# A change to a kernel

A Trainium2 kernel in raw Bass. Each change is traced through the code before it is run; then its result is given, and at the end why.

## The inputs

The reference program's inputs, by name, type and shape:

~~~text
x: float32 [8, 1024, 512]
cond_1024: float32 [8, 512]
L0_cond_Wqkv: float32 [512, 1536]
L0_cond_bqkv: float32 [1536]
L0_cond_Wproj: float32 [512, 512]
L0_cond_bproj: float32 [512]
L0_cond_W1: float32 [512, 2048]
L0_cond_b1: float32 [2048]
L0_cond_W2: float32 [2048, 512]
L0_cond_b2: float32 [512]
L0_cond_Wt: float32 [512, 3072]
L0_cond_bt: float32 [3072]
L0_cond_g1: float32 [512]
L0_cond_be1: float32 [512]
L0_cond_g2: float32 [512]
L0_cond_be2: float32 [512]
L1_cond_w_proj: float32 [1024, 512]
L1_cond_b_proj: float32 [1024]
L1_cond_rms_weight: float32 [512]
~~~

## The kernel

This version passes the check below. Parts that the changes do not touch are left out, as marked.

~~~python
import numpy as np
from contextlib import ExitStack
import concourse.bass as bass
from concourse import mybir
def build_block(nc, t, out):
    fp32 = mybir.dt.float32
    fp32r = mybir.dt.float32r
    ALU = mybir.AluOpType
    ACT = mybir.ActivationFunctionType
    AX = mybir.AxisListType
    B, L, D = t["x"].shape
    P = 128
    H, HD = 16, 32
# ... lines 14 to 16 left out
    CH = 512
    NCH = L // CH
    TT = CH // P
    NG = H * HD // P
    GH = P // HD
    KT = L // P
    LN_EPS, RMS_EPS, Q_EPS = 1e-5, 1e-6, 1e-5
    SCALE = float(HD) ** -0.5
    ROUND = 12582912.0
    NC = B * NCH
    RAW = 3 * D // 2
    WR = t["w_proj"].shape[0] // P
    BT, GAMMA, BETA, BQK, B1 = 0, (24, 32), (28, 36), 40, 48
    GATE1, GATE1_BIAS, GATE2, GATE2_BIAS, RMS_SCALE, RMS_SHIFT = range(6)
    PARTS = 3 * HD
    ROWS = PARTS + 2
    NU = B * NG * NCH
# ... lines 34 to 47 stand in the diff
    NPC = KM // HB
    TR, SIDE, MM = (0, 1), 2, (3, 4, 5, 6, 7)
    SMAX, ST, PV_BANK, DEN_BANK = (0, 1, 2), (3, 4, 5), 6, 7
    ACC, TR2, UP = (0, 1, 2, 3), (4, 5), (6, 7)
    whole = ExitStack()
    with whole:
        def sem(name):
            return whole.enter_context(nc.semaphore(name))
        def sems(name, n):
            return [sem(f"{name}{i}") for i in range(n)]
        ALIGN = 32
        holes = [[(nc.sbuf_base + ALIGN - 1) // ALIGN * ALIGN, nc.sbuf_top // ALIGN * ALIGN]]
        class Region:
            def __init__(self, top=False):
                self.spans, self.top = [], top
            def __call__(self, name, shape, dt=fp32):
# ... lines 64 to 72 left out
                self.spans.append((at, at + size))
                return nc.alloc_sbuf_tensor_at(name, shape, dt, offset=at)
            def close(self):
                cuts = sorted([list(x) for x in self.spans] + [x for x in holes if x[0] < x[1]])
                holes[:] = []
                for lo, hi in cuts:
                    if holes and holes[-1][1] == lo:
                        holes[-1][1] = hi
                    else:
                        holes.append([lo, hi])
# ... lines 83 to 93 left out
        h_full = [s1(f"h_full{i}", [P, CH]) for i in range(2)]
        hT = [(s1(f"hT_hi{i}", [P, KD, CH], fp32r), s1(f"hT_lo{i}", [P, KD, CH], fp32r))
              for i in range(2)]
        qk_out = [s1(f"qk_out{i}", [P, 2, CH], fp32r) for i in range(3)]
# ... lines 98 to 117 left out
        cq = sq("cq", [B, D])
        cq_tmp = sq("cq_tmp", [B, D])
        cqT = sq("cqT", [P, KD, B])
        small = sq("small", [P, 16])
        ones_sq = sq("ones_sq", [P, P])
        out_bias = sq("out_bias", [B, 3, D])
        emb = sq("emb", [B, 2, D])
        sq.close()
        early = Region(top=True)
        wproj_region = Region(top=True)
        k_stack = [early("k_stack0", [ROWS, GH, L], fp32r)]
        q_stack = [None, early("q_stack1", [ROWS, GH, CH], fp32r)]
        v_group = [early("v_group0", [P, KT, P])]
        q_stack[0] = early("q_stack0", [ROWS, GH, CH], fp32r)
        max_part = early("max_part", [P, N_MAX])
# ... lines 133 to 139 stand in the diff
        s2 = Region()
        project_region = Region(top=True)
# ... lines 142 to 149 stand in the diff
        gated = [project_region(f"gated{i}", [P, D]) for i in range(2)]
        gates = [s2("gates_other", [P, D]), project_region("gates_last", [P, D])]
        den_turned = project_region("den_turned", [P, CH])
        den_inv = project_region("den_inv", [P, CH // HD])
        weighted = [project_region(f"weighted{i}", [P, CH]) for i in range(2)]
        last = Region(top=True)
        gate1_bias = last("gate1_bias", [P, D])
        s2.close()
        early.close()
        s3 = Region()
        w_raw_region = Region(top=True)
        w_raw = [w_raw_region(f"w_raw{i}", [P, HB * D]) for i in range(3)]
        x1 = [last("x1_0", [P, TT, D])]
        xn_mlp = last("xn2", [P, TT, D])
        w1_hi, w1_lo, w2_hi, w2_lo = [], [], [], []
        def piece_buffers(count):
            for n in range(len(w1_hi), len(w1_hi) + count):
                w1_hi.append(s3(f"w1_hi{n}", [P, KD, HB * P], fp32r))
                w1_lo.append(s3(f"w1_lo{n}", [P, KD, HB * P], fp32r))
                w2_hi.append(s3(f"w2_hi{n}", [P, HB, D], fp32r))
                w2_lo.append(s3(f"w2_lo{n}", [P, HB, D], fp32r))
        piece_buffers(NPC // 2)
        h_hi = s3("h2_hi", [P, KD, CH], fp32r)
        h_lo = s3("h2_lo", [P, KD, CH], fp32r)
        g_full = [s3(f"g_full{i}", [P, CH]) for i in range(2)]
        work = [s3(f"work{i}", [P, CH]) for i in range(2)]
        g_parts = [s3(f"g_parts{i}", [P, 2, CH], fp32r) for i in range(3)]
# ... lines 177 to 185 left out
        x1.append(s3("x1_1", [P, TT, D]))
        y_out = [s3(f"y_out{i}", [P, D]) for i in range(2)]
        psum = whole.enter_context(nc.psum_tensor("psum", [P, 8, 512], fp32))
# ... lines 189 to 201 left out
        act_wprojhi, dve_wprojlo = sem("act_wprojhi"), sem("dve_wprojlo")
        a_cond, a_vec, a_bv, a_wtg = sem("a_cond"), sem("a_vec"), sem("a_bv"), sem("a_wt_gate")
        a_wt, a_wraw, a_x = sems("a_wt", 2), sems("a_wraw", KD), sems("a_x", 2)
        a_qk, a_v = sems("a_qk", 3), sems("a_v", 3)
        a_rowb, a_rows, a_wp, a_cq, a_ob = (sem("a_row_bias"), sem("a_rows"), sem("a_wp"),
                                            sem("a_cq"), sem("a_out_bias"))
        a_wproj = sem("a_wproj")
        pe_smax, dve_smax, dve_gather = sem("pe_smax"), sem("dve_smax"), sem("dve_gather")
        dve_neghi = sem("dve_neghi")
        pe_st, act_exp, pe_pv, act_weighted = (sem("pe_st"), sem("act_exp"), sem("pe_pv"),
                                               sem("act_weighted"))
        pool_sum, pe_den, dve_turned, dve_recip, dve_spread, dve_attn = (
            sem("pool_sum"), sem("pe_den"), sem("dve_turned"), sem("dve_recip"),
            sem("dve_spread"), sem("dve_attn"))
        act_ahi, pool_alo, pe_proj2, dve_gated = (sem("act_ahi"), sem("pool_alo"),
# ... lines 217 to 222 stand in the diff
        dve_norm2, act_sqrt2, dve_xn2 = sem("dve_norm2"), sem("act_sqrt2"), sem("dve_xn2")
        pe_tr2, dve_full2, act_h2, dve_lo2 = (sem("pe_tr2"), sem("dve_full2"), sem("act_h2"),
                                              sem("dve_lo2"))
        pe_up, act_g, act_ghi, dve_glo, pe_down = (sem("pe_up"), sem("act_g"), sem("act_ghi"),
                                                   sem("dve_glo"), sem("pe_down"))
        dve_y2, dve_x2, act_sq, dve_rms, act_rms = (sem("dve_y2"), sem("dve_x2"), sem("act_sq"),
                                                    sem("dve_rms"), sem("act_rms"))
        dve_out, pool_out, pool_bias = sem("dve_out"), sem("pool_out"), sem("pool_bias")
        def side_step(c, j):
# ... lines 232 to 239 stand in the diff
            sp.dma_start(cond[:, :], t["cond"]).then_inc(a_cond, 16)
            sp.dma_start(x_bufs[0][:, :, :], x_chunk(0)).then_inc(a_x[0], 16)
            for name, at, n in (("bt", 0, 24), ("g1", 24, 4), ("be1", 28, 4), ("g2", 32, 4),
                                ("be2", 36, 4), ("bqkv", 40, 8), ("b1", 48, KM)):
                sp.dma_start(vec_rows[at:at + n, :],
                             t[name][0:n * P].rearrange("(n p) -> n p", p=P)).then_inc(a_vec, 16)
            wt_view = t["Wt"].rearrange("(k p) n -> p k n", p=P)
            sp.dma_start(wt[0][:, :, 0:2 * D], wt_view[:, :, 0:2 * D]).then_inc(a_wt[0], 16)
            for k in range(KD):
                sp.dma_start(wqkv_raw[k][:, :],
                             t["Wqkv"][k * P:(k + 1) * P, 0:RAW]).then_inc(a_wraw[k], 16)
            for k in range(KD):
                sp.wait_ge(act_wsplit, k + 1)
                sp.wait_ge(pool_wsplit, k + 1)
                sp.dma_start(wqkv_raw[k][:, :],
# ... lines 255 to 261 left out
            for c in range(NC):
                b, half = divmod(c, NCH)
# ... lines 264 to 267 left out
                for j in range(2 * KD):
# ... lines 269 to 271 left out
                    sp.dma_start(
                        qk_dram[b, :, j * P:(j + 1) * P, half * CH:(half + 1) * CH]
# ... lines 274 to 278 left out
                for i in range(TT):
                    n = c * TT + i
                    at = half * CH + i * P
# ... lines 282 to 284 left out
        def x_chunk(c):
            b, half = divmod(c, NCH)
            return t["x"][b, half * CH:(half + 1) * CH, :].rearrange("(t p) d -> p t d", p=P)
# ... lines 288 to 312 left out
                sp.wait_ge(dve_rows, 7)
                sp.dma_start(rows_dram[4:6, :, :].rearrange("n b d -> b n d"),
                             emb[:, :, :]).then_inc(a_rows, 16)
        def sp_early_load(sp, j):
            if j == 0:
                sp.wait_ge(a_rows, 48)
                for i in range(3):
                    sp.wait_ge(a_qk[i], 16 * ((2 * 2 * KD + 2 - i) // 3))
                load_keys(sp, 0)
            elif j == 1:
                load_q(sp, 0)
            elif j == 2:
                load_q(sp, 1)
            elif j == 3:
                for i in range(3):
# ... lines 328 to 334 stand in the diff
            at = D + g * P
            for n, part in enumerate((0, 1, 0)):
                sp.dma_start(
                    k_stack[G % 2][n * HD:(n + 1) * HD, :, :].bitcast(fp32),
                    qk_dram[b, part, at:at + P, :].rearrange("(h d) t -> d h t", h=GH)
                ).then_inc(a_k[G % 2], 16)
        def load_values(sp, G):
            b, g = divmod(G, NG)
            sp.dma_start(v_group[G % 2][:, :, :],
                         v_dram[b, :, g * P:(g + 1) * P].rearrange("(k p) f -> p k f", p=P)
                         ).then_inc(a_vg[G % 2], 16)
        def load_q(sp, u):
            G, h = divmod(u, NCH)
            b, g = divmod(G, NG)
            for n, part in enumerate((0, 0, 1)):
                sp.dma_start(
                    q_stack[u % 3][n * HD:(n + 1) * HD, :, :].bitcast(fp32),
                    qk_dram[b, part, g * P:(g + 1) * P, h * CH:(h + 1) * CH]
                    .rearrange("(h d) t -> d h t", h=GH)).then_inc(a_q[u % 3], 16)
        def send_max(sp, u):
            sp.wait_ge(dve_neghi, u + 1)
            sp.wait_ge(dve_smax, ring_of_send(u) + 1)
            if u >= 3:
                sp.wait_ge(pe_st, (u - 2) * 32)
            for n, m in enumerate((negmax_hi, negmax_lo)):
                sp.dma_start(q_stack[u % 3][PARTS + n:PARTS + n + 1, :, :].bitcast(fp32),
                             m[:, :].bitcast(fp32)).then_inc(a_m[u % 3], 16)
# ... lines 362 to 368 stand in the diff
                if between:
                    between()
                pe.matmul(dst, lh, rh, start=n == 0, stop=False)
                pe.matmul(dst, lh, rl, start=False, stop=False)
                last = pe.matmul(dst, ll, rh, start=False, stop=n == len(terms) - 1)
            return last
        def pe_setup_part(pe):
            pe.wait_ge(act_silu, 1)
            pe.wait_ge(pool_const, 2)
            for k in range(KD):
                i = pe.transpose(psum[:, MM[0], k * B:(k + 1) * B], silu[:, k * P:(k + 1) * P],
                                 ident[0:B, 0:B])
            i.then_inc(pe_setup, 1)
            pe.wait_ge(a_vec, 7 * 16)
            pe.transpose(psum[:, MM[1], 0:64], vec_rows[:, :],
# ... lines 384 to 448 left out
        def pe_maximum(pe, at):
            u, n = divmod(at.n, N_MAX)
# ... lines 451 to 454 left out
            h, rest = divmod(n, TT * NCH)
            i, kh = divmod(rest, NCH)
# ... lines 457 to 461 left out
            pe.matmul(psum[:, SMAX[at.turn % 3], :], q_stack[u % 3][0:PARTS, h, i * P:(i + 1) * P],
                      k_stack[G % 2][0:PARTS, h, kh * CH:(kh + 1) * CH], start=True,
                      stop=True).then_inc(pe_smax, 1)
            at.turn += 1
        def pe_send_max(pe, at, u):
            pe.wait_ge(dve_smax, at.turn - 2)
            pe.wait_ge(dve_gather, u + 1)
            pe.transpose(psum[0:GH * TT, SMAX[at.turn % 3], 0:P], max_q[:, :],
                         ident[:, :]).then_inc(pe_smax, 1)
            at.turn += 1
        def pe_stage1(pe, at):
# ... lines 473 to 477 left out
            def early():
                if at.n < N_MAX + LEAD:
                    pe_maximum(pe, at)
            for c in range(NC):
# ... lines 482 to 486 left out
                for j in range(3 * KD):
# ... lines 488 to 509 left out
                    three_pass(pe, psum[:, MM[n % 5], :], terms,
                               early if last else None).then_inc(pe_proj1, 1)
                    if KD <= j < 2 * KD and not last:
                        pe_features(pe, c + 1, j - KD)
                    if j < 2 * KD:
                        pe_side_work(pe, side_step(c, j))
        def act_stage1(act):
            act.wait_ge(a_cond, 16)
            act.activation(silu[:, :], cond[:, :], ACT.Silu).then_inc(act_silu, 1)
            act_sqrt(act, 0)
            act_split_wqkv(act, 0)
            for f in range(KD):
                act_feature(act, 0, f)
            act_split_wqkv(act, 1)
            for c in range(NC):
                last = c == NC - 1
# ... lines 526 to 532 stand in the diff
                    act.wait_ge(pe_proj1, c * 12 + j + 1)
                    if n == 0:
                        act.wait_ge(dve_setup, 2)
                    if n >= 3:
                        act.wait_ge(a_qk[n % 3], 16 * (n // 3))
                    act.activation(qk_out[n % 3][:, 0, :], psum[:, MM[(c * 12 + j) % 5], :],
                                   ACT.Identity,
                                   bias=cols[:, BQK + j:BQK + j + 1]).then_inc(act_qk, 1)
                    if j == 1 and not last:
                        act_sqrt(act, c + 1)
                    if j >= KD and not last:
                        act_feature(act, c + 1, j - KD)
                    k = side_step(c, j)
                    if k is not None and 15 <= k <= 36 and k % 3 == 0:
                        r = k // 3 - 5
# ... lines 548 to 566 left out
        def dve_normalise(dve, c):
# ... lines 568 to 579 left out
            dve.tensor_scalar(inv_std[:, :], moments[:, :, 1], LN_EPS, None,
                              ALU.add).then_inc(dve_norm1, 1)
# ... lines 582 to 590 left out
        def dve_norm_vectors(dve, half):
# ... lines 592 to 599 left out
            dve.tensor_tensor(shift, view[:, 0, :, :], col(bt_at), ALU.add)
            dve.scalar_tensor_tensor(scale, view[:, 1, :, :], 1.0, col(bt_at + KD), ALU.add,
                                     ALU.add).then_inc(side_free, 1)
# ... lines 603 to 606 left out
            dve.tensor_tensor(shift, shift, tmp[:, :, :], ALU.add).then_inc(dve_ln, 1)
            dve.tensor_tensor(scale, scale, col(GAMMA[half]), ALU.mult).then_inc(dve_ln, 1)
        def dve_feature(dve, c, f):
# ... lines 610 to 617 left out
            dve.tensor_scalar(h_full[n % 2][:, :], psum[:, TR[n % 2], :],
                              ln_scale[:, 0, f, b:b + 1], ln_shift[:, 0, f, b:b + 1], ALU.mult,
                              ALU.add).then_inc(dve_full, 1)
# ... lines 621 to 628 left out
        def dve_side_work(dve, k):
            if k == 1:
                dve_norm_vectors(dve, 1)
            elif k in (2, 3):
# ... lines 633 to 637 left out
                dve.tensor_tensor(rows[:, 0, :], psum[0:B, SIDE, :], row_bias[:, 0, :],
                                  ALU.add).then_inc(side_free, 1)
# ... lines 640 to 642 left out
            elif k in (5, 6, 7, 8):
# ... lines 644 to 648 left out
                for r in (2 * (k - 5), 2 * (k - 5) + 1):
                    dve.tensor_reduce(small[:, 8 + r:9 + r], wp[:, r, :], axis=AX.X, op=ALU.add,
# ... lines 651 to 664 left out
            elif k is not None and 12 <= k <= 33 and k % 3 == 0:
# ... lines 666 to 669 left out
                dve.tensor_scalar(o[:, :], i, small[:, 2:3], ROUND, ALU.mult,
                                  ALU.add).then_inc(dve_side, 1)
# ... lines 672 to 680 left out
                dve.tensor_tensor(i, i, o[:, :], ALU.add).then_inc(dve_side, 1)
            elif k == 36:
# ... lines 683 to 696 left out
                dve.tensor_scalar(cq_tmp[:, :], cq[:, :], small[0:B, 7:8], ROUND, ALU.mult,
                                  ALU.add).then_inc(dve_side, 1)
# ... lines 699 to 708 left out
                dve.tensor_tensor(cq[:, :], cq[:, :], cq_tmp[:, :],
                                  ALU.add).then_inc(dve_side, 1)
# ... lines 711 to 714 left out
            elif k == 40:
                dve.wait_ge(a_ob, 48)
                for n in range(2):
                    dve.wait_ge(pe_side, 15 + n)
                    dve.tensor_tensor(emb[:, n, :], psum[0:B, SIDE, :], out_bias[:, n, :],
                                      ALU.add).then_inc(side_free, 1)
                dve.wait_ge(side_free, 16)
                dve.scalar_tensor_tensor(emb[:, 0, :], emb[:, 0, :], 1.0, out_bias[:, 2, :],
                                         ALU.add, ALU.mult).then_inc(dve_rows, 3)
        def dve_maximum(dve, at):
            u, n = divmod(at.n, N_MAX)
# ... lines 726 to 734 left out
            if n == N_MAX - 1:
# ... lines 736 to 741 left out
        def dve_send_max(dve, at, u):
# ... lines 743 to 746 left out
            dve.tensor_scalar(negmax_hi[:, :], psum[0:GH * TT, bank, 0:P], -1.0, None,
                              ALU.mult).then_inc(dve_neghi, 1)
            dve.wait_ge(dve_neghi, u + 1)
            dve.scalar_tensor_tensor(negmax_lo[:, :], psum[0:GH * TT, bank, 0:P], -1.0,
# ... lines 751 to 753 left out
        def dve_stage1(dve, at):
# ... lines 755 to 757 left out
            dve.wait_ge(pe_setup, 2)
            dve.tensor_copy(cols[:, :], psum[:, MM[1], 0:64]).then_inc(dve_setup, 1)
            dve_normalise(dve, 0)
            dve_norm_vectors(dve, 0)
            for f in range(KD):
                dve_feature(dve, 0, f)
                if f:
                    dve_feature_lo(dve, 0, f - 1)
            dve_feature_lo(dve, 0, KD - 1)
            def early(count):
                for _ in range(count):
                    if at.n < N_MAX + LEAD:
                        dve_maximum(dve, at)
            for c in range(NC):
                last = c == NC - 1
# ... lines 773 to 779 stand in the diff
                    n = c * 2 * KD + j
                    if last:
                        early(KD)
                    dve.wait_ge(act_qk, n + 1)
                    if n >= 3:
                        dve.wait_ge(a_qk[n % 3], 16 * (n // 3))
                    o = qk_out[n % 3]
                    dve.scalar_tensor_tensor(o[:, 1, :], psum[:, MM[(c * 12 + j) % 5], :],
                                             cols[:, BQK + j:BQK + j + 1],
                                             o[:, 0, :].bitcast(fp32), ALU.add,
                                             ALU.subtract).then_inc(dve_evict1, 1)
                    if j == 1 and not last:
                        dve_normalise(dve, c + 1)
                    if j >= KD and not last:
                        dve_feature(dve, c + 1, j - KD)
# ... lines 795 to 798 left out
                for i in range(TT):
                    n = c * TT + i
                    if last:
                        early(KD)
# ... lines 803 to 807 left out
                    dve.tensor_tensor(v_out[n % 3][:, :], psum[:, MM[(c * 12 + 8 + i) % 5], :],
                                      bv[:, :], ALU.add).then_inc(dve_evict1, 1)
# ... lines 810 to 831 left out
        def sp_attention(sp):
# ... lines 833 to 838 left out
            for u in range(NU):
                G, half = divmod(u, NCH)
# ... lines 841 to 856 left out
                for what in ORDER:
                    if what == "!" and u + 1 < NU:
                        send_max(sp, u + 1)
                    elif what == "V":
                        values += 1
                        if values == PV_LAG and half == 0 and G + 1 < NGRP:
                            if u:
                                sp.wait_ge(pe_pv, KT * u)
# ... lines 865 to 872 left out
        def store_gated(sp, n):
            b, i = divmod(n, KT)
# ... lines 875 to 877 left out
        def pe_score(pe, u, kt, h):
            G = u // NCH
            n = (u * KT + kt) * GH + h
            if kt == 0 and h == 0:
                pe.wait_ge(a_m[u % 3], 32 * (u // 3 + 1))
                pe.wait_ge(pool_ones, min(G, 1) + 1)
            if n >= 3:
                pe.wait_ge(act_exp, n - 2)
            pe.matmul(psum[:, ST[n % 3], :], k_stack[G % 2][0:ROWS, h, kt * P:(kt + 1) * P],
                      q_stack[u % 3][0:ROWS, h, :], start=True, stop=True).then_inc(pe_st, 1)
        def pe_values(pe, u, kt):
            G = u // NCH
            pe.wait_ge(act_exp, (u * KT + kt + 1) * GH)
            if kt == 0:
                pe.wait_ge(a_vg[G % 2], 16 * (G // 2 + 1))
                if u:
                    pe.wait_ge(act_weighted, u)
# ... lines 895 to 914 stand in the diff
            if m == 0:
                pe.wait_ge(act_ahi, n + 1)
                pe.wait_ge(pool_alo, n + 1)
                if n == 0:
                    pe.wait_ge(dve_wprojlo, 1)
            k, kind = divmod(m, 3)
            left, right = ((hi, wproj_hi), (hi, wproj_lo), (lo, wproj_hi))[kind]
            i = pe.matmul(psum[:, bank, :], left[:, k, :], right[:, k, :], start=m == 0,
                          stop=m == 3 * KD - 1)
            if m == 3 * KD - 1:
                i.then_inc(pe_proj2, 1)
        def pe_project(pe, n, bank):
            for m in range(3 * KD):
                pe_project_product(pe, n, bank, m)
        def pe_attention(pe, at):
            pe.wait_ge(dve_evict1, NC * 12)
            for u in range(NU):
                scores, values, dens, products = 0, 0, 0, 0
                for what in ORDER:
                    if what == "s":
                        pe_score(pe, u, *divmod(scores, GH))
# ... lines 936 to 940 left out
                    elif what == "V":
                        if values >= PV_LAG:
                            pe_values(pe, u, values - PV_LAG)
                        elif u:
                            pe_values(pe, u - 1, values - PV_LAG + KT)
                        values += 1
                    elif what == "D" and u:
                        pe_denominators(pe, u - 1, dens)
# ... lines 949 to 953 left out
                        products += 1
        def act_project(act, n):
            b, i = divmod(n, KT)
            if n < TAIL[1]:
                act.wait_ge(dve_attn, 8 * (b + 1) if n < TAIL[0] else NU - 1)
            elif i == KT // 2:
                act.wait_ge(dve_attn, NU)
            if n >= 2:
                act.wait_ge(pe_proj2, n - 1)
            act.activation(attn_hi[n % 2][:, :, :], attn[b % 2][:, :, i * P:(i + 1) * P],
                           ACT.Copy).then_inc(act_ahi, 1)
        def act_weigh(act, u):
            act.wait_ge(pe_pv, KT * (u + 1))
            if u >= 2:
# ... lines 968 to 976 stand in the diff
            for u in range(NU):
                tile = u - PROJ_LAG
                scores = 0
# ... lines 980 to 996 stand in the diff
                        act_weigh(act, u - 1)
# ... lines 998 to 1004 stand in the diff
        def dve_recip_columns(dve, u):
            dve.wait_ge(dve_turned, u + 1)
            if u:
                dve.wait_ge(dve_spread, u)
            dve.reciprocal(den_inv[:, :], den_turned[:, :].rearrange("p (n q) -> p n q", q=HD)
                           [:, :, 0]).then_inc(dve_recip, 1)
        def dve_spread_columns(dve, u):
            dve.wait_ge(dve_recip, u + 1)
            dve.transpose(psum[:, DEN_BANK, :].rearrange("p (n q) -> p n q", q=HD),
                          den_inv[:, :].unsqueeze(2).to_broadcast([P, CH // HD, HD])
                          ).then_inc(dve_spread, 1)
        def dve_normalise_attention(dve, u):
            G, half = divmod(u, NCH)
            b, g = divmod(G, NG)
# ... lines 1019 to 1023 left out
            dve.tensor_tensor(attn[b % 2][:, g, half * CH:(half + 1) * CH], weighted[u % 2][:, :],
                              psum[:, DEN_BANK, :], ALU.mult).then_inc(dve_attn, 1)
        def dve_gate(dve, n, bank):
            b = n // KT
            dve.wait_ge(pe_proj2, n + 1)
            if n % KT == 0:
# ... lines 1030 to 1034 left out
        def dve_attention(dve, at):
# ... lines 1036 to 1040 left out
            for u in range(NU):
                for what in ORDER:
# ... lines 1043 to 1046 left out
                    elif what == "g" and u - PROJ_LAG >= 1:
                        dve_gate(dve, u - PROJ_LAG - 1, DEN_BANK)
                    elif what == "t" and u:
                        dve_turn(dve, u - 1)
                    elif what == "r" and u:
                        dve_recip_columns(dve, u - 1)
                    elif what == "p" and u:
                        dve_spread_columns(dve, u - 1)
                    elif what == "n" and u:
                        dve_normalise_attention(dve, u - 1)
        def pool_project(pool, n):
            b, i = divmod(n, KT)
            pool.wait_ge(act_ahi, n + 1)
            if n >= 2:
                pool.wait_ge(pe_proj2, n - 1)
# ... lines 1062 to 1067 stand in the diff
            pool.wait_ge(dve_wprojlo, 1)
            for i in range(3):
                pool.wait_ge(a_qk[i], 16 * ((NC * 8 + 2 - i) // 3))
                pool.wait_ge(a_v[i], 16 * ((NC * 4 + 2 - i) // 3))
# ... lines 1072 to 1091 stand in the diff
        def tail_bank(n):
            return SMAX[(FIRST_TAIL + n - TAIL[0]) % 3]
        def weight_view(m):
            n, which = divmod(m, 2)
            raw = w_raw[m % 3]
            at = n * HB
            if which == 0:
                return (raw[:, :].rearrange("p (a b) -> p a b", a=KD),
                        t["W1"].rearrange("(k p) m -> p k m", p=P)[:, :, at * P:(at + HB) * P],
                        w1_hi[n], w1_lo[n])
            return (raw[:, :].rearrange("p (a b) -> p a b", a=HB),
                    t["W2"].rearrange("(k p) m -> p k m", p=P)[:, at:at + HB, :],
                    w2_hi[n], w2_lo[n])
        def load_weights(sp, m):
            view, src, _, _ = weight_view(m)
# ... lines 1107 to 1120 left out
        def load_x1(sp, c):
            b, half = divmod(c, NCH)
            sp.dma_start(x1[c % 2][:, :, :],
                         t["x"][b, half * CH:(half + 1) * CH, :]
                         .rearrange("(t p) d -> p t d", p=P)).then_inc(a_x1[c % 2], 16)
        def load_gated(sp, c):
            b, half = divmod(c, NCH)
            sp.dma_start(xn_mlp[:, :, :],
                         gated_dram[b, half * CH:(half + 1) * CH, :]
# ... lines 1130 to 1134 left out
            for n in range(4):
                sp.dma_start(rows3[:, n, :],
                             rows_dram[GATE2 + n, b].partition_broadcast(P)).then_inc(a_r3, 16)
        TAIL_SPLITS = 6
        def load_first_chunk(sp):
            sp.wait_ge(pe_pv, KT * (NU - 2))
            sp.wait_ge(pe_st, 32 * (NU - 2))
            sp.wait_ge(pe_smax, ring_of_send(NU - 3) + 1)
            for i in range(2):
                sp.wait_ge(a_gated[i], 16 * (TT // 2))
            load_x1(sp, 0)
            load_gated(sp, 0)
            load_gate1_bias(sp, 0)
            for m in range(3):
                load_weights(sp, m)
# ... lines 1150 to 1156 stand in the diff
            load_rows3(sp, 0)
            loaded = 3
            for n, tile in enumerate(TAIL[1:], 1):
                store_gated(sp, tile)
                if n in (3, 4, 6, 7, 8):
                    load_weights(sp, loaded)
                    loaded += 1
            return TAIL_SPLITS, loaded
        def pe_tail(pe):
            at = TAIL[0]
            for kt in range(KT - PV_LAG, KT):
                pe_values(pe, NU - 1, kt)
# ... lines 1169 to 1177 stand in the diff
                pe_project(pe, tile, tail_bank(tile))
                if n in (6, 7):
                    pe_transpose_h(pe, 0, (2 * n - 12, 2 * n - 11))
        def act_tail(act):
            act_project(act, TAIL[0])
# ... lines 1183 to 1189 stand in the diff
            act_weights(act, 1)
            act_project(act, TAIL[6])
            act_sqrt_mlp(act, 0)
            act_project(act, TAIL[7])
            act_weights(act, 2)
            act_project(act, TAIL[8])
            act_transpose_h(act, 0, (0, 1))
            act_weights(act, 3)
            act_transpose_h(act, 0, (2, 3))
            for m in range(4, TAIL_SPLITS):
                act_weights(act, m)
            return TAIL_SPLITS
        def dve_tail(dve):
            at = TAIL[0]
            dve_gate(dve, at - 1, DEN_BANK)
            dve_gate(dve, at, tail_bank(at))
            dve_gate(dve, at + 1, tail_bank(at + 1))
            dve_turn(dve, NU - 1)
# ... lines 1208 to 1214 stand in the diff
                if n == 3:
                    dve_normalise_mlp(dve, 0)
                if n in (6, 7):
                    dve_transpose_h(dve, 0, (2 * n - 12, 2 * n - 11))
        def pool_residual(pool, c):
            for k in range(4):
                pool_residual_part(pool, c, k)
        def pool_residual_part(pool, c, k):
            what, half = divmod(k, 2)
            at = slice(half * TT // 2, (half + 1) * TT // 2)
            o = x1[c % 2][:, at, :]
            if what == 0:
                pool.wait_ge(a_x1[c % 2], 16 * (c // 2 + 1))
                pool.wait_ge(a_g1b, 16 * (c // NCH + 1))
                pool.tensor_tensor(o, o,
                                   gate1_bias[:, :].unsqueeze(1).to_broadcast([P, TT // 2, D]),
                                   ALU.add).then_inc(pool_x1, 1)
            else:
                pool.wait_ge(a_gr, 16 * (c + 1))
                pool.wait_ge(pool_x1, 4 * c + half + 1)
# ... lines 1235 to 1244 stand in the diff
            pool_project(pool, TAIL[6])
            pool_weights(pool, 1)
            pool_project(pool, TAIL[7])
            pool_project(pool, TAIL[8])
            for m in range(2, TAIL_SPLITS):
                pool_weights(pool, m)
            return TAIL_SPLITS
        def sp_mlp(sp, done, loaded):
            for c in range(NC + 1):
                b, half = divmod(c, NCH)
                live = c < NC
                if live:
                    for i in range(KM):
                        if c == 0 and done < 2 * NPC:
                            if loaded < 2 * NPC:
# ... lines 1260 to 1264 left out
                        if i == 10 and c + 1 < NC:
                            if c == 0:
                                sp.wait_ge(act_w12, 2 * NPC)
                                sp.wait_ge(pool_w12, 2 * NPC)
                                for k in range(2):
                                    sp.wait_ge(a_gated[k], 16 * (B * KT // 2))
# ... lines 1271 to 1284 left out
        def store_y(sp, c, n):
            b, half = divmod(c, NCH)
            at = half * CH + n * P
# ... lines 1288 to 1290 left out
        def pe_transpose_h(pe, c, blocks):
            for f in blocks:
# ... lines 1293 to 1297 left out
                elif n == 0:
                    pe.wait_ge(act_exp, NU * 32)
# ... lines 1300 to 1303 left out
        def pe_up_tile(pe, c, i):
            piece, at = divmod(i, HB)
# ... lines 1306 to 1320 left out
        def pe_down_tile(pe, c, i):
            piece, at = divmod(i, HB)
# ... lines 1323 to 1328 left out
            for m in range(TT):
                cut = slice(m * P, (m + 1) * P)
                if i == 0:
                    if c:
                        pe.wait_ge(dve_y2, (c - 1) * TT + m + 1)
                    elif m == 0:
                        pe.wait_ge(dve_gated, B * KT)
# ... lines 1336 to 1386 left out
        def act_mlp(act, done):
            for c in range(NC + 1):
                if 0 < c < NC:
                    act_transpose_h(act, c, range(KD))
                if c < NC:
                    for i in range(KM):
                        if c == 0 and done < 2 * NPC:
                            if done == NPC:
                                act.wait_ge(dve_gated, B * KT)
                                act.wait_ge(pe_proj2, B * KT)
                                for k in range(2):
                                    act.wait_ge(a_gated[k], 16 * (B * KT // 2))
# ... lines 1399 to 1407 left out
        def dve_normalise_mlp(dve, c):
# ... lines 1409 to 1420 left out
            dve.tensor_scalar(inv_std2[:, :], moments2[:, :, 1], LN_EPS, None,
                              ALU.add).then_inc(dve_norm2, 1)
# ... lines 1423 to 1431 left out
        def dve_transpose_h(dve, c, blocks):
            b = c // NCH
            for f in blocks:
# ... lines 1435 to 1444 left out
                dve.tensor_scalar(work[f % 2][:, :], psum[:, TR2[n % 2], :],
                                  ln_scale[:, 1, f, b:b + 1], ln_shift[:, 1, f, b:b + 1],
                                  ALU.mult, ALU.add).then_inc(dve_full2, 1)
# ... lines 1448 to 1461 left out
        def dve_finish_first(dve, c):
            for n in range(TT):
# ... lines 1464 to 1477 left out
                dve.tensor_tensor(x1[c % 2][:, n, :], x1[c % 2][:, n, :], work[n % 2][:, :],
                                  ALU.add).then_inc(dve_x2, 1)
        def dve_finish_second(dve, c):
            dve.wait_ge(act_sq, (c + 1) * TT)
            dve.tensor_scalar(square_sum[:, :], square_sum[:, :], 1.0 / D, RMS_EPS, ALU.mult,
                              ALU.add).then_inc(dve_rms, 1)
# ... lines 1484 to 1516 left out
        def pool_finish_third(pool, c, n):
# ... lines 1518 to 1520 left out
            pool.tensor_tensor(y[:, :], y[:, :], rows3[:, 3, :], ALU.add).then_inc(pool_out, 1)
        def pool_mlp(pool, done):
            for c in range(NC + 1):
                if c < NC:
                    for i in range(KM):
                        if c == 0 and done < 2 * NPC:
                            if done == NPC:
                                pool.wait_ge(dve_gated, B * KT)
                                pool.wait_ge(pe_proj2, B * KT)
                                for k in range(2):
                                    pool.wait_ge(a_gated[k], 16 * (B * KT // 2))
# ... lines 1532 to 1537 left out
                        if i == 10:
                            pool.wait_ge(dve_xn2, c + 1)
                            pool.wait_ge(a_r3, 64 * (c // NCH + 1))
                            pool.tensor_tensor(
                                x1[c % 2][:, :, :], x1[c % 2][:, :, :],
                                rows3[:, 1, :].unsqueeze(1).to_broadcast([P, TT, D]),
                                ALU.add).then_inc(pool_bias, 1)
# ... lines 1545 to 1581 left out
def kernel(**inputs):
# ... lines 1583 to 1586 left out
    for name, a in inputs.items():
        short = _SHORT.get(name, name.replace("L0_cond_", "").replace("L1_cond_", ""))
# ... lines 1589 to 1597 left out
~~~

## The check

Each version is built for the chip and then run in the instruction-level simulator with its race detector on. The run must end, and the outputs must be finite and agree with the reference within bounds. A version can fail by a data race, a semaphore race, a deadlock, NaN or inf, wrong values, a read of memory that it has not written, or a refusal by the build. The simulator fills memory that was never written with NaN and refuses most reads of bytes that still belong to an earlier tile.

## Change 1, to the kernel above

~~~diff
--- before.py
+++ after.py
@@ -34,14 +34,14 @@
     NGRP = B * NG
     PER_B = NG * NCH
     N_MAX = GH * TT * NCH
-    ORDER = ("sgmsmsmsmDsmsmmssmasVDmssmsmmswDVtmrmmspssmVVV!n"
-             "VssmjmjmjjsjmsmssmjmjsmsjmjssmsmjsjmsmmjsssmmVV")
+    ORDER = ("smmssmswmVVmgsmssmmsVssmsamsmsmsVDmsmssmmsmsVm"
+             "smsmsmsmsDVVtrpVn!msjsmjmjmjssmjsjmmjjjmsmsjjmj")
     LAST = KT - 1
     SUMMED = KT - 2
-    AHEAD = 0
-    LEAD = N_MAX + AHEAD - ORDER.split("!")[0].count("m")
+    LEAD = N_MAX - ORDER.split("!")[0].count("m")
     PV_LAG = 2
-    RING = 6
+    ROUND_TILES = (0, 1, 4)
+    BEFORE = {0: 1, 1: 4, 4: 0}
     PROJ_LAG = PER_B + 1
     TAIL = list(range(NU - PROJ_LAG, B * KT))
     HB = 2
@@ -133,7 +133,7 @@
         max_q = early("max_q", [P, GH * TT])
         negmax_hi = early("negmax_hi", [GH * TT, P], fp32r)
         negmax_lo = early("negmax_lo", [GH * TT, P], fp32r)
-        prob_sum = [early("prob_sum0", [P, GH, CH])]
+        probs_round = [early("probs_round0", [P, GH, CH])]
         wproj_hi = wproj_region("wproj_hi", [P, KD, D], fp32r)
         wproj_lo = wproj_region("wproj_lo", [P, KD, D], fp32r)
         s1.close()
@@ -142,8 +142,9 @@
         k_stack.append(s2("k_stack1", [ROWS, GH, L], fp32r))
         q_stack.append(s2("q_stack2", [ROWS, GH, CH], fp32r))
         v_group.append(s2("v_group1", [P, KT, P]))
-        prob_sum.append(s2("prob_sum1", [P, GH, CH]))
-        probs = [s2(f"probs{i}", [P, GH, CH]) for i in range(RING)]
+        probs_round += [s2(f"probs_round{i}", [P, GH, CH]) for i in (1, 2)]
+        probs_own = {kt: s2(f"probs{kt}", [P, GH, CH]) for kt in range(KT)
+                     if kt not in ROUND_TILES}
         attn = [s2("attn_other", [P, NG, L]), project_region("attn_last", [P, NG, L])]
         attn_hi = [project_region(f"attn_hi{i}", [P, NG, P], fp32r) for i in range(2)]
         attn_lo = [project_region(f"attn_lo{i}", [P, NG, P], fp32r) for i in range(2)]
@@ -217,6 +218,7 @@
                                                   sem("pe_proj2"), sem("dve_gated"))
         a_k, a_q, a_m, a_vg = sems("a_k", 2), sems("a_q", 3), sems("a_m", 3), sems("a_vg", 2)
         a_gated, a_g = sems("a_gated", 2), sems("a_g", 2)
+        a_merge = sems("a_merge", 2)
         a_wr, act_w12, pool_w12 = sems("a_wr", 3), sem("act_w12"), sem("pool_w12")
         a_x1, a_g1b, a_r3, a_y = sems("a_x1", 2), sem("a_gate1_bias"), sem("a_rows3"), sems("a_y", 2)
         a_gr, pool_x1 = sem("a_gated_read"), sem("pool_x1")
@@ -232,8 +234,10 @@
             return None if j in (1, 2) else c * 6 + {0: 0}.get(j, j - 2)
         def piece_of(n):
             return (n + 1) * P > RAW
-        def slot(u, kt):
-            return (u * KT + kt) % RING
+        def probs(u, kt):
+            if kt in ROUND_TILES:
+                return probs_round[(u + ROUND_TILES.index(kt) + 1) % 3]
+            return probs_own[kt]
         def sums_done(u, kt):
             return (SUMMED - 1) * u + max(kt, 1)
         def sp_stage1(sp):
@@ -328,7 +332,7 @@
                     sp.wait_ge(a_v[i], 16 * ((2 * TT + 2 - i) // 3))
                 load_values(sp, 0)
             elif j == 4:
-                sp.dma_start(prob_sum[0][:, :, :],
+                sp.dma_start(probs_round[0][:, :, :],
                              t["Wproj"].rearrange("(k p) n -> p k n", p=P)).then_inc(a_wproj, 16)
         def load_keys(sp, G):
             b, g = divmod(G, NG)
@@ -362,7 +366,7 @@
         def ring_of_send(u):
             if u == 0:
                 return N_MAX
-            return min(N_MAX * (u + 1) + AHEAD, N_MAX * NU) + u
+            return N_MAX * (u + 1) + u
         def three_pass(pe, dst, terms, between=None):
             last = None
             for n, (lh, ll, rh, rl) in enumerate(terms):
@@ -526,7 +530,7 @@
                 if last:
                     act.wait_ge(a_wproj, 16)
                     act.wait_ge(side_free, 16)
-                    act.activation(wproj_hi[:, :, :], prob_sum[0][:, :, :],
+                    act.activation(wproj_hi[:, :, :], probs_round[0][:, :, :],
                                    ACT.Copy).then_inc(act_wprojhi, 1)
                 for j in range(2 * KD):
                     n = c * 2 * KD + j
@@ -773,7 +777,7 @@
                 if last:
                     dve.wait_ge(a_wproj, 16)
                     dve.wait_ge(act_wprojhi, 1)
-                    dve.tensor_tensor(wproj_lo[:, :, :], prob_sum[0][:, :, :],
+                    dve.tensor_tensor(wproj_lo[:, :, :], probs_round[0][:, :, :],
                                       wproj_hi[:, :, :].bitcast(fp32),
                                       ALU.subtract).then_inc(dve_wprojlo, 1)
                 for j in range(2 * KD):
@@ -895,20 +899,22 @@
             for h in range(GH):
                 i = pe.matmul(psum[h * HD:(h + 1) * HD, PV_BANK, :],
                               v_group[G % 2][:, kt, h * HD:(h + 1) * HD],
-                              probs[slot(u, kt)][:, h, :], start=kt == 0, stop=kt == LAST)
+                              probs(u, kt)[:, h, :], start=kt == 0, stop=kt == LAST)
             i.then_inc(pe_pv, 1)
         def pe_denominators(pe, u, n):
-            term = prob_sum[u % 2] if n == 2 else probs[slot(u, SUMMED + n)]
             if n == 0:
                 if u - PROJ_LAG >= 0:
                     pe.wait_ge(dve_gated, u - PROJ_LAG + 1)
                 elif u:
                     pe.wait_ge(dve_attn, u)
-            if n == 2:
                 pe.wait_ge(pool_sum, sums_done(u, SUMMED - 1))
+                term = probs(u, 0)
+            else:
+                pe.wait_ge(a_merge[u % 2], 16 * (u // 2 + 1))
+                term = probs(u, LAST)
             for h in range(GH):
                 i = pe.matmul(psum[h * HD:(h + 1) * HD, DEN_BANK, :], ones[:, :], term[:, h, :],
-                              start=n == 0, stop=n == 2)
+                              start=n == 0, stop=n == 1)
             i.then_inc(pe_den, 1)
         def pe_project_product(pe, n, bank, m):
             hi, lo = attn_hi[n % 2], attn_lo[n % 2]
@@ -968,9 +974,20 @@
                 act.wait_ge(dve_attn, u - 1)
             act.activation(weighted[u % 2][:, :], psum[:, PV_BANK, :],
                            ACT.Copy).then_inc(act_weighted, 1)
+        def act_wait_for_buffer(act, u, kt):
+            act.wait_ge(pe_pv, u * KT + kt + 1)
+            if kt == 0:
+                act.wait_ge(pe_den, 2 * u + 1)
+            elif kt < SUMMED:
+                act.wait_ge(pool_sum, sums_done(u, kt))
+            elif kt == SUMMED:
+                act.wait_ge(a_merge[u % 2], 16 * (u // 2 + 1))
+            else:
+                act.wait_ge(pe_den, 2 * u + 2)
         def act_attention(act):
             act.wait_ge(pe_proj1, NC * 12)
             act.wait_ge(dve_evict1, NC * 12)
+            act.wait_ge(dve_wprojlo, 1)
             for i in range(3):
                 act.wait_ge(a_qk[i], 16 * ((NC * 8 + 2 - i) // 3))
                 act.wait_ge(a_v[i], 16 * ((NC * 4 + 2 - i) // 3))
@@ -980,17 +997,11 @@
                 for what in ORDER:
                     if what == "s":
                         kt, h = divmod(scores, GH)
-                        k = u * KT + kt
-                        if h == 0 and k >= RING:
-                            pu, pk = divmod(k - RING, KT)
-                            act.wait_ge(pe_pv, k - RING + 1)
-                            if pk >= SUMMED:
-                                act.wait_ge(pe_den, 3 * pu + pk - SUMMED + 1)
-                            else:
-                                act.wait_ge(pool_sum, sums_done(pu, pk))
-                        n = k * GH + h
+                        if h == 0 and u:
+                            act_wait_for_buffer(act, u - 1, BEFORE.get(kt, kt))
+                        n = (u * KT + kt) * GH + h
                         act.wait_ge(pe_st, n + 1)
-                        act.activation(probs[slot(u, kt)][:, h, :], psum[:, ST[n % 3], :],
+                        act.activation(probs(u, kt)[:, h, :], psum[:, ST[n % 3], :],
                                        ACT.Exp, scale=SCALE).then_inc(act_exp, 1)
                         scores += 1
                     elif what == "w" and u:
@@ -998,7 +1009,7 @@
                     elif what == "a" and tile >= 0:
                         act_project(act, tile)
         def dve_turn(dve, u):
-            dve.wait_ge(pe_den, 3 * (u + 1))
+            dve.wait_ge(pe_den, 2 * (u + 1))
             if u:
                 dve.wait_ge(dve_recip, u)
             dve.transpose(den_turned[:, :], psum[:, DEN_BANK, :]).then_inc(dve_turned, 1)
@@ -1062,6 +1073,11 @@
             pool.tensor_tensor(attn_lo[n % 2][:, :, :], attn[b % 2][:, :, i * P:(i + 1) * P],
                                attn_hi[n % 2][:, :, :].bitcast(fp32),
                                ALU.subtract).then_inc(pool_alo, 1)
+        def pool_merge(pool, u):
+            pool.wait_ge(act_exp, KT * (u + 1) * GH)
+            pool.wait_ge(pe_pv, KT * (u + 1))
+            pool.dma_start(out=probs(u, LAST)[:, :, :], in_=probs(u, SUMMED)[:, :, :],
+                           accum_op=ALU.add).then_inc(a_merge[u % 2], 16)
         def pool_attention(pool):
             pool.wait_ge(pe_proj1, NC * 12)
             pool.wait_ge(dve_evict1, NC * 12)
@@ -1072,20 +1088,17 @@
             pool.memset(k_stack[1][PARTS:ROWS, :, :].bitcast(fp32), 1.0).then_inc(pool_ones, 1)
             pool.wait_ge(pool_ones, 2)
             for u in range(NU):
-                total = prob_sum[u % 2]
+                if u:
+                    pool_merge(pool, u - 1)
+                total = probs(u, 0)
                 for kt in range(1, SUMMED):
                     pool.wait_ge(act_exp, (u * KT + kt + 1) * GH)
                     if kt == 1:
-                        if u >= 2:
-                            pool.wait_ge(pe_den, 3 * (u - 1))
-                        pool.tensor_tensor(total[:, :, :], probs[slot(u, 0)][:, :, :],
-                                           probs[slot(u, 1)][:, :, :],
-                                           ALU.add).then_inc(pool_sum, 1)
+                        pool.wait_ge(pe_pv, u * KT + 1)
                     else:
                         pool.wait_ge(pool_sum, sums_done(u, kt - 1))
-                        pool.tensor_tensor(total[:, :, :], total[:, :, :],
-                                           probs[slot(u, kt)][:, :, :],
-                                           ALU.add).then_inc(pool_sum, 1)
+                    pool.tensor_tensor(total[:, :, :], total[:, :, :], probs(u, kt)[:, :, :],
+                                       ALU.add).then_inc(pool_sum, 1)
                     if kt == 1 and u - PROJ_LAG >= 0:
                         pool_project(pool, u - PROJ_LAG)
         FIRST_TAIL = ring_of_send(NU - 1) + 1
@@ -1150,7 +1163,7 @@
         def sp_tail(sp):
             store_gated(sp, TAIL[0] - 1)
             store_gated(sp, TAIL[0])
-            sp.wait_ge(pe_den, 3 * NU)
+            sp.wait_ge(pe_den, 2 * NU)
             sp.wait_ge(pool_sum, sums_done(NU - 1, SUMMED - 1))
             sp.wait_ge(act_weighted, NU)
             sp.wait_ge(dve_gated, TAIL[0] + 1)
@@ -1169,9 +1182,8 @@
             pe.wait_ge(dve_smax, FIRST_TAIL)
             pe_project(pe, at, tail_bank(at))
             pe_denominators(pe, NU - 1, 0)
+            pe_project(pe, at + 1, tail_bank(at + 1))
             pe_denominators(pe, NU - 1, 1)
-            pe_project(pe, at + 1, tail_bank(at + 1))
-            pe_denominators(pe, NU - 1, 2)
             for n, tile in enumerate(TAIL[2:], 2):
                 if n >= 3:
                     pe.wait_ge(dve_gated, tile - 2)
@@ -1183,7 +1195,7 @@
             act_weigh(act, NU - 1)
             for n in (1, 2, 3, 4):
                 act_project(act, TAIL[n])
-            act.wait_ge(pe_den, 3 * NU)
+            act.wait_ge(pe_den, 2 * NU)
             act.wait_ge(pool_sum, sums_done(NU - 1, SUMMED - 1))
             act_weights(act, 0)
             act_project(act, TAIL[5])
@@ -1208,7 +1220,7 @@
             dve_recip_columns(dve, NU - 1)
             dve_spread_columns(dve, NU - 1)
             dve_normalise_attention(dve, NU - 1)
-            dve.wait_ge(pe_den, 3 * NU)
+            dve.wait_ge(pe_den, 2 * NU)
             dve.wait_ge(pool_sum, sums_done(NU - 1, SUMMED - 1))
             for n, tile in enumerate(TAIL[2:], 2):
                 dve_gate(dve, tile, tail_bank(tile))
@@ -1235,10 +1247,11 @@
                 pool.tensor_tensor(o, o, xn_mlp[:, at, :], ALU.add).then_inc(pool_x1, 1)
         def pool_tail(pool):
             pool_project(pool, TAIL[0])
+            pool_merge(pool, NU - 1)
             for n in (1, 2, 3, 4):
                 pool_project(pool, TAIL[n])
                 pool_residual_part(pool, 0, n - 1)
-            pool.wait_ge(pe_den, 3 * NU)
+            pool.wait_ge(pe_den, 2 * NU)
             pool.wait_ge(act_weighted, NU)
             pool_project(pool, TAIL[5])
             pool_weights(pool, 0)
~~~

### Trace

1. Inventory, in diff order.
 - `ORDER` is rewritten, `AHEAD` and `RING` go, `LEAD` is redefined, and `ROUND_TILES`/`BEFORE` appear.
 - `prob_sum0` becomes `probs_round0`; in `s2`, one `prob_sum` and six `probs` become two `probs_round` and five `probs_own`.
 - `a_merge` is a new pair of semaphores.
 - `probs(u, kt)` replaces `slot`.
 - The Wproj load, its split and `ring_of_send` are renamed or simplified.
 - `pe_denominators` has two terms, so `pe_den` counts 2 per unit.
 - `act_wait_for_buffer` and a `dve_wprojlo` wait in ACT are new.
 - `pool_merge` adds tile 6 into tile 7 by an accumulating DMA; Pool sums in place in tile 0.
 - The tails move from 3*NU to 2*NU, and PE issues the second term after a projection.

2. Sizes. The printed factors fit NCH=2, KT=8, GH=4, TT=4, N_MAX=32, PER_B=8, PROJ_LAG=9, NU=64 (B=8). One probs buffer is 4*512*4 = 8192 bytes per partition. `early` had one and has one; `s2` had 1+6 and has 2+5. The growth is zero and each position keeps its size.

3. Buffer rotation. Tile 0 uses round (u+1)%3, tile 1 (u+2)%3, tile 4 u%3. For u=0 these are 1, 2, 0; u=1: 2, 0, 1; u=15: 1, 2, 0. Does `BEFORE` name the true previous owner? At u=1, tile 0 takes 2, which was (0,1); tile 1 takes 0, which was (0,4); tile 4 takes 1, which was (0,0). `BEFORE = {0: 1, 1: 4, 4: 0}` says exactly this.

4. Is every reader of the old owner covered before ACT overwrites?
 - Old tile 1: `pe_pv` u*8+2 and `pool_sum` sums_done(u,1)=5u+1, the Pool read of it.
 - Old tiles 2 to 5: `pe_pv` and sums 5u+kt.
 - Old tile 0 holds the total, read by PE denominators 0: `pe_den >= 2*u + 1`. That term itself waited for 5u+5 sums.
 - Old tile 6 is read by the DMA: `a_merge`, at the full 16.
 - Old tile 7 is read by denominator 1: `pe_den >= 2*u + 2`.
 Every reader has its wait.

5. Pool in place. Before `total += probs(u,1)`, PE must have read tile 0 raw: `pool.wait_ge(pe_pv, u * KT + 1)`. The ACT writes of tiles 0 and 1 are covered by `act_exp` (u*8+2)*4. Later adds wait on the previous `pool_sum`, which satisfies the Trainium skill's GPSIMD page on Pool cores not being a barrier for each other. The five additions give tiles 0 to 5; the merge gives 6+7; the two matmul terms sum all eight.

6. Merge DMA. It is an add issued from Pool, which the Trainium skill's DMA page names as the accumulate-capable issuer (SWDGE), fp32 SBUF to fp32 SBUF with 128 partitions outermost. Could something else touch tile 7 during the read-modify-write? `act_exp` 32(u+1) covers its writer and `pe_pv` 8(u+1) its PE reader; ACT rewrites it only after `pe_den` 2u+2, which follows `a_merge`. Tile 6 is not rewritten before `a_merge`.

7. `a_merge` counts. Unit 0 waits for 16 on sem 0, unit 1 for 16 on sem 1, unit 2 for 32 on sem 0, unit 15 for 128 on sem 1. Can merge 2 be in flight with merge 0? Merge 2 waits for all exps of unit 2, and ACT passed unit 1's tile 6 only after merge 0's full count. They cannot overlap.

8. Wproj staging. It sits in round 0, whose first attention writer is ACT's (0,4). The new `act.wait_ge(dve_wprojlo, 1)` orders the DVE read before it, and ACT's own Copy too, since DVE had waited for `act_wprojhi`. Rounds 1 and 2 lie in `s2`; ACT writes them after `pe_proj1`, `dve_evict1` and the `a_qk`/`a_v` drains, the same gate its other `s2` buffers have.

9. ORDER against the maxima. The first literal holds 18 m and the second 4 before `!`, total 22, so LEAD=10. Stage 1 makes 42 maxima; 22 more in unit 0 give 64, completing unit 1 at `!`. Stage 1 offers 12*4=48 places, enough for 42. Sends: `ring_of_send(1)` = 64+1 = 65, matching 64 maxima plus one earlier send; for 15 it is 512+15=527, which the old min also gives.

10. ORDER against the values. V1 and V2 finish the previous unit's tiles 6 and 7. V3 (tile 0) has 8 scores before it, V4 (tile 1) 14, V5 (tile 2) 19, V6 to V8 (tiles 3, 4, 5) 24, where 4, 8, 12, 16, 20 and 24 are needed. Two D entries match the two terms. Tiles 6 and 7 of the scores follow `!`, with the projection products there.

11. Deadlock in a middle unit, u=8. ACT tile 0 needs sum (7,1), tile 1 sum (7,4): Pool gets those without unit 8. `w` needs `pe_pv` 64; PE issues V1, V2 after four scores, which ACT has already served. Pool merge 7 then runs ahead of Pool's kt=1. D0 stands after score 14 and before score 15; ACT's tile 4 starts at its 17th exp, so PE is not blocked behind it. D1 stands after score 24, ahead of tile 7's first exp (the 29th), and needs only merge 7. Tile 6, the 25th exp, needs merge 7 as well. `g` precedes the D0 need for `dve_gated` u-9 counts. No cycle appears.

12. Pool project with `a`. At u=9 Pool reaches it after sum kt=1; ACT issues `a` after 11 exps, and tile 2's wait is on unit 8's sum, already made. This closes.

13. Bank DEN. Between D0 and D1 PE writes other banks, so term 1 (start=False) adds onto term 0. DVE turns after 2(u+1), when both are complete. Previous DVE reads are covered by `dve_gated` or `dve_attn` at n=0. The lines guarding the j products are left out; the edit does not alter them.

14. Tail. PE values 6 and 7 of unit 63 raise `pe_pv` to 512; project(55) needs `pool_alo`, which Pool issues before the merge. The merge waits only on values already issued. Then Pool projects TAIL[1]=56, PE projects 56, then denominator 1. ACT's project 56 follows `act_weigh`, which depends on those values. Pool's merge does not wait for its own completion, so no cycle exists. Buffers reused by the weight splits wait for `pe_den` 128, which implies merge 63 landed and sum 320 was read.

15. Early loads. `load_first_chunk` waits for units before 62. From the top, w_raw, x1_0 and xn2 (12+8+8 KiB) cover k_stack0, q_stack1 and v_group0 (16+8+4 KiB), not the probs; units 62 and 63 use k_stack1, v_group1, q_stack 2 and 0.

16. Weighing. No fault is found. The riskiest access is the accumulating DMA on tile 7; `pool.wait_ge(pe_pv, KT * (u + 1))` before it and `a_merge` in `pe_denominators` after it close it. The remaining risk lies in the left-out lines and in the dense new order. The forecast is a pass.

Verdict before the run: it passes the check (chance of passing: 79 in 100).

### Result

The version read memory that it had not written, or went out of bounds.

~~~text
RuntimeError: Attempt to read data for sbuf tensor probs7_120 (id: 77) accessed memory that's potentially conflicting with
  - hT_hi0_61 (line 74, 
~~~

## Trying a fix

The message, cut after `line 74, `, says that a read of `probs7_120` touched bytes still counted as those of `hT_hi0_61`; 120, 77 and 61 are identifiers. `probs7` is tile `LAST`, so some of it was never written. Each unit needs KT*GH = 8*4 = 32 entries `s`. The new `ORDER` has 19 in its first literal, 5 before `!` and 7 after it: 31. Head 3 of tile 7 gets no score and no exp. `act_exp` is a bare count, so unit 1's first exp raises it to 32 and lets `pe_values(pe, u - 1, 7)` and `pool_merge(pool, 0)` read that head. The rewritten `ORDER` set this off. The repair has to supply one `s`. Placed after `!`, it keeps the 22 `m`, the value positions and `LEAD`. The other counts hold: 32 `m`, 8 `V`, 12 `j`, 2 `D`.

~~~diff
--- before.py
+++ after.py
@@ -36,5 +36,5 @@
     N_MAX = GH * TT * NCH
     ORDER = ("smmssmswmVVmgsmssmmsVssmsamsmsmsVDmsmssmmsmsVm"
-             "smsmsmsmsDVVtrpVn!msjsmjmjmjssmjsjmmjjjmsmsjjmj")
+             "smsmsmsmsDVVtrpVn!msjsmjmjmjssmjsjmmjjjmsmsjjsmj")
     LAST = KT - 1
     SUMMED = KT - 2
~~~

With 32 `s` per unit, all four heads of tile 7 are written before `act_exp` reaches 32*(u+1), and `n` again matches the counts of `pe_st` and `act_exp`. No space changes. The added score is the 32nd, after D1, so ACT's tile 7 wait on `pe_den` can be met, and no bank of the projection is touched. The remaining risk is a second fault that this early stop hid, in the accumulating merge or in the left-out guards of the products. A pass is likelier than not. Chance of passing: 80 in 100.

The patched version passed the check.

The pass confirms that the missing `s` was the whole fault that the check met. It does not settle the patched version on a chip, where it was not run. The patch cures the fault: it adds a score that the kernel owes, adds no wait and gives up no part of the change. One run cannot show that the end of the string is the only workable place, and no other printed place carries the slip.

## Why change 1 failed

The rule comes from the code: `scores` restarts at 0 in each unit, and `(u * KT + kt) * GH + h` counts 32 scores per unit. The number of `s` in `ORDER` therefore has to equal KT*GH. The replaced order held 32, which protected tile 7.

The h = 3 matmul of `pe_values` is the likely first reader, since `pool_merge` needs `pe_pv` 8, which comes only after it.

A chip would be harmed too (not run). It would use stale bytes. It would then stall at unit 1's last `V`: PE wants `act_exp` 56, but ACT has reached 54 and waits for `pe_st` 56, which stands at 55.

The trace in hindsight. Step 10 went wrong: "Tiles 6 and 7 of the scores follow `!`". It counted 24 scores before `!` correctly but took the remaining 8 as given. Counting `s` over both literals, as was done for `m` before `!`, would have exposed the gap.

Step 6 rests on the same assumption: "`act_exp` 32(u+1) covers its writer" is false, because a unit adds only 31 and unit 0's threshold is met by the next unit's first exp. Step 16's claim that the waits around the merge "close it" fails for the same reason: they order the merge, but one head of its tile 7 was never written.

Step 11's "No cycle appears" is also false. In unit 1 the eighth `V` waits for `act_exp` 56, which is 25 more than the 31 that unit 0 leaves, while PE has issued only 24 scores of that unit and ACT can make only 23 of its exps. Unit 8 is never reached. Step 14's tail waits can never be met.

Step 9 counted only the `m` before `!`; the full 32 is correct. The patched version makes the assumption of step 10 true and leaves its count before `!` as it was.

To carry over. When a change rewrites an issue-order string, count every letter over the whole string against the number of operations it must issue (here `s` against KT*GH). Thresholds computed from loop indices do not notice a missing operation and can be met by a later unit's increment.
